# Column 0's gated input moved to GpSimd and a retired column, with a three-part median compare and the gate fold moved into the group norm

A Trainium2 kernel in raw Bass, reviewed for correctness before it was run.

## The reference

~~~python
import numpy as np
import jax
import jax.numpy as jnp
def _softmax(x, axis=-1):
    return jax.nn.softmax(x, axis=axis)
def _gelu(x):
    return jax.nn.gelu(x, approximate=True)
def _silu(x):
    return jax.nn.silu(x)
def _sigmoid(x):
    return jax.nn.sigmoid(x)
def _layernorm(x, axis=-1, eps=1e-05):
    m = jnp.mean(x, axis=axis, keepdims=True)
    v = jnp.var(x, axis=axis, keepdims=True)
    return (x - m) / jnp.sqrt(v + eps)
def _scatter_add(tgt, idx, src, axis=0):
    return tgt.at[idx].add(src)
def _segment_sum(src, seg, n):
    return jax.ops.segment_sum(src, seg, n)
kernel_name = 'mk_conv_preact_d4_conv_nchw2048_r2_3e54d6'
def setup_inputs(seed: int=0):
    np.random.seed(seed)
    _w = jnp.asarray
    def _rec_inputs():
        import jax
        import jax.numpy as jnp
        _gk = jax.random.key(seed)
        x = -7.109e-05 + 0.9999 * jax.random.normal(jax.random.fold_in(_gk, 1), (4, 1024, 32, 32), jnp.float32)
        return x
    x = _rec_inputs()
    def _L0_conv_setup():
        import jax, jax.numpy as jnp
        import numpy as np
        BN_EPS = 1e-05
        key = jax.random.key(seed)
        k1, k2 = jax.random.split(key)
        B, C, H, W = (8, 1024, 32, 32)
        x = jax.random.normal(k1, (B, C, H, W), dtype=jnp.float32)
        cfc_w = jax.random.normal(k2, (C, 3), dtype=jnp.float32) * 0.1
        bn_w = jnp.ones((C,), dtype=jnp.float32)
        bn_b = jnp.zeros((C,), dtype=jnp.float32)
        return {'x': x, 'cfc_w': cfc_w, 'bn_w': bn_w, 'bn_b': bn_b}
    _L0_conv_all = _L0_conv_setup()
    _L0_conv_in = {k: v for k, v in _L0_conv_all.items() if k in ('cfc_w', 'bn_w', 'bn_b')}
    del _L0_conv_all
    def _L1_conv_setup():
        import jax, jax.numpy as jnp
        import numpy as np
        BN_EPS = 1e-05
        key = jax.random.key(seed)
        k1, k2 = jax.random.split(key)
        B, C, H, W = (8, 1024, 32, 32)
        x = jax.random.normal(k1, (B, C, H, W), dtype=jnp.float32)
        cfc_w = jax.random.normal(k2, (C, 3), dtype=jnp.float32) * 0.1
        bn_w = jnp.ones((C,), dtype=jnp.float32)
        bn_b = jnp.zeros((C,), dtype=jnp.float32)
        return {'x': x, 'cfc_w': cfc_w, 'bn_w': bn_w, 'bn_b': bn_b}
    _L1_conv_all = _L1_conv_setup()
    _L1_conv_in = {k: v for k, v in _L1_conv_all.items() if k in ('cfc_w', 'bn_w', 'bn_b')}
    del _L1_conv_all
    def _L2_conv_setup():
        import jax, jax.numpy as jnp
        import numpy as np
        BN_EPS = 1e-05
        key = jax.random.key(seed)
        k1, k2 = jax.random.split(key)
        B, C, H, W = (8, 1024, 32, 32)
        x = jax.random.normal(k1, (B, C, H, W), dtype=jnp.float32)
        cfc_w = jax.random.normal(k2, (C, 3), dtype=jnp.float32) * 0.1
        bn_w = jnp.ones((C,), dtype=jnp.float32)
        bn_b = jnp.zeros((C,), dtype=jnp.float32)
        return {'x': x, 'cfc_w': cfc_w, 'bn_w': bn_w, 'bn_b': bn_b}
    _L2_conv_all = _L2_conv_setup()
    _L2_conv_in = {k: v for k, v in _L2_conv_all.items() if k in ('cfc_w', 'bn_w', 'bn_b')}
    del _L2_conv_all
    def _L3_conv_setup():
        import jax, jax.numpy as jnp
        import numpy as np
        key = jax.random.key(seed)
        k1, k2, k3 = jax.random.split(key, 3)
        N, C, H, W = (4, 1024, 32, 48)
        feature = jax.random.normal(k1, (N, C, H, W), dtype=jnp.float32)
        conv_w = jax.random.normal(k2, (C, C, 1, 9), dtype=jnp.float32) * 0.01
        conv_b = jax.random.normal(k3, (C,), dtype=jnp.float32) * 0.01
        prelu_a = jnp.asarray(0.25, dtype=jnp.float32)
        return {'feature': feature, 'conv_w': conv_w, 'conv_b': conv_b, 'prelu_a': prelu_a}
    _L3_conv_all = _L3_conv_setup()
    _L3_conv_in = {k: v for k, v in _L3_conv_all.items() if k in ('conv_w', 'conv_b', 'prelu_a')}
    del _L3_conv_all
    return {'x': x, 'L0_conv_cfc_w': _L0_conv_in['cfc_w'], 'L0_conv_bn_w': _L0_conv_in['bn_w'], 'L0_conv_bn_b': _L0_conv_in['bn_b'], 'L1_conv_cfc_w': _L1_conv_in['cfc_w'], 'L1_conv_bn_w': _L1_conv_in['bn_w'], 'L1_conv_bn_b': _L1_conv_in['bn_b'], 'L2_conv_cfc_w': _L2_conv_in['cfc_w'], 'L2_conv_bn_w': _L2_conv_in['bn_w'], 'L2_conv_bn_b': _L2_conv_in['bn_b'], 'L3_conv_conv_w': _L3_conv_in['conv_w'], 'L3_conv_conv_b': _L3_conv_in['conv_b'], 'L3_conv_prelu_a': _L3_conv_in['prelu_a']}
def reference(x, L0_conv_cfc_w, L0_conv_bn_w, L0_conv_bn_b, L1_conv_cfc_w, L1_conv_bn_w, L1_conv_bn_b, L2_conv_cfc_w, L2_conv_bn_w, L2_conv_bn_b, L3_conv_conv_w, L3_conv_conv_b, L3_conv_prelu_a):
    import jax
    import jax.numpy as jnp
    def _L0_conv_ref(x, cfc_w, bn_w, bn_b):
        import jax, jax.numpy as jnp
        import numpy as np
        BN_EPS = 1e-05
        b, c, h, w = x.shape
        xf = x.reshape(b, c, h * w)
        mean = jnp.mean(xf, axis=-1)
        mx = jnp.max(xf, axis=-1)
        std = jnp.std(xf, axis=-1, ddof=1)
        u = jnp.stack([mean, mx, std], axis=-1)
        med = jnp.median(u.reshape(b, -1), axis=-1)[:, None, None]
        u = jax.lax.stop_gradient((u - med) ** 3)
        z = jnp.einsum('bck,ck->bc', u, cfc_w)
        z = z / jnp.sqrt(jnp.float32(1.0) + BN_EPS) * bn_w + bn_b
        g = jax.nn.sigmoid(z)
        return x * g[:, :, None, None]
    def _L1_conv_ref(x, cfc_w, bn_w, bn_b):
        import jax, jax.numpy as jnp
        import numpy as np
        BN_EPS = 1e-05
        b, c, h, w = x.shape
        xf = x.reshape(b, c, h * w)
        mean = jnp.mean(xf, axis=-1)
        mx = jnp.max(xf, axis=-1)
        std = jnp.std(xf, axis=-1, ddof=1)
        u = jnp.stack([mean, mx, std], axis=-1)
        med = jnp.median(u.reshape(b, -1), axis=-1)[:, None, None]
        u = jax.lax.stop_gradient((u - med) ** 3)
        z = jnp.einsum('bck,ck->bc', u, cfc_w)
        z = z / jnp.sqrt(jnp.float32(1.0) + BN_EPS) * bn_w + bn_b
        g = jax.nn.sigmoid(z)
        return x * g[:, :, None, None]
    def _L2_conv_ref(x, cfc_w, bn_w, bn_b):
        import jax, jax.numpy as jnp
        import numpy as np
        BN_EPS = 1e-05
        b, c, h, w = x.shape
        xf = x.reshape(b, c, h * w)
        mean = jnp.mean(xf, axis=-1)
        mx = jnp.max(xf, axis=-1)
        std = jnp.std(xf, axis=-1, ddof=1)
        u = jnp.stack([mean, mx, std], axis=-1)
        med = jnp.median(u.reshape(b, -1), axis=-1)[:, None, None]
        u = jax.lax.stop_gradient((u - med) ** 3)
        z = jnp.einsum('bck,ck->bc', u, cfc_w)
        z = z / jnp.sqrt(jnp.float32(1.0) + BN_EPS) * bn_w + bn_b
        g = jax.nn.sigmoid(z)
        return x * g[:, :, None, None]
    def _L3_conv_ref(feature, conv_w, conv_b, prelu_a):
        import jax, jax.numpy as jnp
        import numpy as np
        Wc = conv_w[:, :, 0, 4]
        def step(prev, x_i):
            y = jnp.einsum('oc,nch->noh', Wc, prev) + conv_b[None, :, None]
            y = jnp.where(y >= 0, y, prelu_a * y)
            cur = y + x_i
            return (cur, cur)
        x = jnp.moveaxis(feature, 3, 0)
        _, fwd_rest = jax.lax.scan(step, x[0], x[1:])
        fl = jnp.concatenate([x[0:1], fwd_rest], axis=0)
        _, bwd_rest = jax.lax.scan(step, fl[-1], fl[:-1], reverse=True)
        out = jnp.concatenate([bwd_rest, fl[-1:]], axis=0)
        return jnp.moveaxis(out, 0, 3)
    def _gn(v, G=32, eps=1e-05):
        B_, C_, H_, W_ = v.shape
        g = v.reshape(B_, G, C_ // G, H_, W_)
        m = jnp.mean(g, axis=(2, 3, 4), keepdims=True)
        s = jnp.var(g, axis=(2, 3, 4), keepdims=True)
        return ((g - m) / jnp.sqrt(s + eps)).reshape(v.shape)
    def _ln_c(v, eps=1e-06):
        m = jnp.mean(v, axis=1, keepdims=True)
        s = jnp.var(v, axis=1, keepdims=True)
        return (v - m) / jnp.sqrt(s + eps)
    def _ln_t(v, eps=1e-05):
        m = jnp.mean(v, axis=-1, keepdims=True)
        s = jnp.var(v, axis=-1, keepdims=True)
        return (v - m) / jnp.sqrt(s + eps)
    def _to_tokens(v):
        B_, C_, H_, W_ = v.shape
        return v.reshape(B_, C_, H_ * W_).transpose(0, 2, 1)
    def _from_tokens(t, like):
        B_, C_, H_, W_ = like.shape
        return t.transpose(0, 2, 1).reshape(B_, C_, H_, W_)
    x = x + _L0_conv_ref(_gn(x), L0_conv_cfc_w, L0_conv_bn_w, L0_conv_bn_b)
    x = x + _L1_conv_ref(_gn(x), L1_conv_cfc_w, L1_conv_bn_w, L1_conv_bn_b)
    x = x + _L2_conv_ref(_gn(x), L2_conv_cfc_w, L2_conv_bn_w, L2_conv_bn_b)
    x = x + _L3_conv_ref(_gn(x), L3_conv_conv_w, L3_conv_conv_b, L3_conv_prelu_a)
    return x
_drawn_inputs = setup_inputs
def setup_inputs(seed=0):
    import zlib
    import numpy as np
    out = dict(_drawn_inputs(seed))
    spreads = {'L0_conv_bn_w': (1.0, 0.6),
     'L0_conv_bn_b': (0.0, 0.534),
     'L1_conv_bn_w': (1.0, 0.6),
     'L1_conv_bn_b': (0.0, 0.8),
     'L2_conv_bn_w': (1.0, 0.6),
     'L2_conv_bn_b': (0.0, 0.8)}
    factors = {'L3_conv_conv_b': 8.0}
    for name, (base, spread) in spreads.items():
        noise = np.random.default_rng([zlib.crc32(name.encode()), seed]).standard_normal(out[name].shape)
        drawn = base * np.exp(spread * noise) if base else spread * noise
        out[name] = jnp.asarray(drawn.astype(out[name].dtype))
    for name, factor in factors.items():
        out[name] = (out[name] * factor).astype(out[name].dtype)
    return out
~~~

## The kernel before

This version passed the check below.

~~~python
import concourse.bass as bass
from concourse import mybir
from contextlib import ExitStack
import itertools
def gated_norm_and_column_scan_kernel(nc, x_cols, w_t, gate_params, conv_bias, prelu_slope, out_cols):
    fp32 = mybir.dt.float32
    fp32r = mybir.dt.float32r
    bf16 = mybir.dt.bfloat16
    i32 = mybir.dt.int32
    ALU = mybir.AluOpType
    ACT = mybir.ActivationFunctionType
    AX = mybir.AxisListType
    P, CT, COLS, NH = x_cols.shape
    N = 4
    H = NH // N
    C = CT * P
    PIX = H * COLS
    LAYERS = gate_params.shape[1]
    GROUP = C // 32
    NSTAT = 3
    MEDIAN_RANK = C * NSTAT // 2 - 1
    GN_EPS = 1e-5
    BN_DIV = 1.0 / (1.0 + 1e-5) ** 0.5
    HALF = C // 2
    STEPS = 2 * (COLS - 1)
    SEARCH_LO, SEARCH_WIDTH = -149 / 256, 2.0
    ARY = 8
    ROUNDS = 8
    VALUES = NSTAT * CT
    BIG = 1e30
    WARM_UPS = 11
    ctx = ExitStack()
    with ctx:
        def sb(name, shape, dt=fp32):
            return ctx.enter_context(nc.sbuf_tensor(name, shape, dt))
        def pb(name, shape, dt=fp32):
            return ctx.enter_context(nc.psum_tensor(name, shape, dt))
        def sem(name):
            return ctx.enter_context(nc.semaphore(name))
        x_sb = sb("x_sb", [P, CT, COLS, NH])
        w_hi = sb("w_hi", [P, CT, C], fp32r)
        w_lo = sb("w_lo", [P, CT, C], fp32r)
        stage = sb("stage", [P, CT * NH])
        ident = sb("ident", [P, P])
        a_scale = sb("a_scale", [P, N, CT])
        a_shift = sb("a_shift", [P, N, CT])
        g_scale = sb("g_scale", [P, N, CT])
        g_shift = sb("g_shift", [P, N, CT])
        bias = sb("bias", [P, CT])
        neg_bias = sb("neg_bias", [P, CT])
        slope = sb("slope", [P, 1])
        neg_slope = sb("neg_slope", [P, 1])
        scratch = ExitStack()
        def tmp(name, shape, dt=fp32):
            return scratch.enter_context(nc.sbuf_tensor(name, shape, dt))
        bn_parts = tmp("bn_parts", [P, CT, N, 2, 6])
        half_max = tmp("half_max", [P, 2, N, CT])
        mean_div = tmp("mean_div", [P, N, CT])
        mean_var = tmp("mean_var", [P, N, CT, 2])
        stat = tmp("stat", [P, N, NSTAT, CT])
        unit = tmp("unit", [P, N, NSTAT, CT])
        tall = tmp("tall", [P, N, NSTAT, CT])
        cube = tmp("cube", [P, N, NSTAT + 1, CT])
        less = tmp("less", [P, VALUES * N * ARY], bf16)
        params = tmp("params", [P, LAYERS, NSTAT + 2, CT])
        group_ones = tmp("group_ones", [P, P])
        ones_bf = tmp("ones_bf", [P, P], bf16)
        ones8 = tmp("ones8", [2 * N, P])
        ticks = tmp("ticks", [P, ARY])
        thr = tmp("thr", [P, N * ARY])
        base = tmp("base", [P, N * ARY])
        few = tmp("few", [P, 2, N * ARY])
        cell = tmp("cell", [P, 2, N])
        lo = tmp("lo", [P, N])
        floors = tmp("floors", [P, 2, N])
        spread = tmp("spread", [P, 2, N, VALUES])
        tops = tmp("tops", [P, 2 * N])
        middle = tmp("middle", [2 * N, 1])
        fold = tmp("fold", [2 * N, N])
        halves = tmp("halves", [2 * N, N])
        gmean = tmp("gmean", [P, N, CT])
        rstd = tmp("rstd", [P, 2, N, CT])
        var = tmp("var", [P, 2, N, CT])
        t1 = tmp("t1", [P, 2, N, CT])
        t2 = tmp("t2", [P, 2, N, CT])
        gate = tmp("gate", [P, N, CT])
        grow = tmp("grow", [P, N, CT])
        pull = tmp("pull", [P, N, CT])
        scaled = tmp("scaled", [P, N, CT])
        scratch.close()
        s_hi = sb("s_hi", [P, CT, NH], fp32r)
        s_lo = sb("s_lo", [P, CT, NH], fp32r)
        act_buf = sb("act_buf", [P, HALF])
        ps_prods = pb("ps_prods", [P, 2 * HALF])
        ps_prod = [ps_prods[:, c * HALF:(c + 1) * HALF] for c in range(2)]
        ps_turns = pb("ps_turns", [P, 2 * 512])
        ps_turn = [ps_turns[:, r * 512:(r + 1) * 512] for r in range(2)]
        ps_below = pb("ps_below", [P, 2 * 512])
        ps_group = pb("ps_group", [P, 512])
        ps_count = ps_below[:, 0:512]
        ps_mid = ps_below[:, 512:1024]
        ps_med = pb("ps_med", [P, 512])
        ps_var = ps_med
        x_loaded = [[sem(f"x_loaded{ct}_{b}") for b in range(2)] for ct in range(CT)]
        act_summed = sem("act_summed")
        act_shift_done = sem("act_shift_done")
        params_loaded = sem("params_loaded")
        folded = sem("folded")
        masks_started = sem("masks_started")
        masks_ready = sem("masks_ready")
        w_staged = [sem(f"w_staged{b}") for b in range(2)]
        w_hi_done = sem("w_hi_done")
        w_lo_done = sem("w_lo_done")
        dve_link = sem("dve_link")
        means_asked = sem("means_asked")
        means_given = sem("means_given")
        vars_asked = sem("vars_asked")
        vars_given = sem("vars_given")
        compared = sem("compared")
        counted = sem("counted")
        tops_ready = sem("tops_ready")
        tops_turned = sem("tops_turned")
        median_ready = sem("median_ready")
        median_spread = sem("median_spread")
        logits_ready = sem("logits_ready")
        gates_ready = sem("gates_ready")
        product_done = sem("product_done")
        raw_copied = sem("raw_copied")
        transposed = sem("transposed")
        biased = sem("biased")
        negated = sem("negated")
        above_added = sem("above_added")
        column_added = sem("column_added")
        hi_written = sem("hi_written")
        state_ready = sem("state_ready")
        a_state_read = sem("a_state_read")
        norm_scaled = sem("norm_scaled")
        norm_ready = sem("norm_ready")
        x_again = sem("x_again")
        out_scaled = sem("out_scaled")
        out_shifted = sem("out_shifted")
        out_ready = sem("out_ready")
        out_stored = sem("out_stored")
        block = ctx.enter_context(nc.Block())
        W_LOADS = 2 * CT
        def w_half(tile, h):
            return tile[:, h // 2, (h % 2) * HALF:(h % 2 + 1) * HALF]
        def stage_half(h):
            return stage[:, (h % 2) * HALF:(h % 2 + 1) * HALF]
        def over_rows(v, cts=CT):
            return v[:, :, :].rearrange("p n c -> p c n").unsqueeze(3).broadcast_to([P, cts, N, H])
        def column(w, ct0=0, cts=CT):
            return x_sb[:, ct0:ct0 + cts, bass.ds(w, 1), :].rearrange("p c w m -> p c (w m)")
        def by_image(col):
            return col.rearrange("p c (n h) -> p c n h", n=N)
        waste = [t[:, :].rearrange("p (w h) -> p w h", w=COLS) for t in (ps_prods, ps_turns)]
        def vector_images(ct):
            return 2 - ct % 2
        act_passes = 1 + sum(2 * (N - vector_images(ct)) for ct in range(CT))
        def round_marks(k):
            return ARY if k == ROUNDS - 1 else ARY - 1
        stage_col = stage[:, :].rearrange("p (c m) -> p c m", c=CT)
        @block.sync
        def _(sp):
            for ct in range(CT):
                for b in range(2):
                    cols = slice(b * COLS // 2, (b + 1) * COLS // 2)
                    sp.dma_start(x_sb[:, ct, cols, :], x_cols[:, ct, cols, :]).then_inc(x_loaded[ct][b], 16)
            for h in range(W_LOADS):
                if h >= 2:
                    sp.wait_ge(w_lo_done, h - 1)
                sp.dma_start(stage_half(h), w_half(w_t, h)).then_inc(w_staged[h % 2], 16)
            sp.wait_ge(w_lo_done, W_LOADS)
            sp.dma_start(stage_col, x_cols[:, :, COLS - 1, :]).then_inc(x_again, 16)
            with sp.Fori(0, COLS - 1) as b:
                w = COLS - 1 - b
                sp.compute_val(w)
                sp.wait_ge(out_ready, b + 1)
                sp.dma_start(stage_col, x_cols[:, :, bass.ds(w - 1, 1), :].rearrange("p c w m -> p c (w m)"))\
                    .then_inc(x_again, 16)
                sp.dma_start(out_cols[bass.ds(w, 1)].rearrange("w p (c m) -> p c (w m)", c=CT), column(w))\
                    .then_inc(out_stored, 16)
            for c in range(2):
                half = slice(4 * c, 4 * c + 4)
                sp.wait_ge(out_ready, COLS + c)
                sp.dma_start(out_cols[0].rearrange("p (c m) -> p c m", c=CT)[:, half, :], column(0, 4 * c, 4))\
                    .then_inc(out_stored, 16)
            sp.wait_ge(out_stored, (COLS + 1) * 16)
        @block.gpsimd
        def _(pool):
            pool.memset(ident[:, :], 0.0).then_inc(masks_started, 1)
            pool.memset(group_ones[:, :], 1.0 / GROUP).then_inc(masks_started, 1)
            pool.memset(ones_bf[:, :], 1.0).then_inc(masks_ready, 1)
            pool.memset(ones8[:, :], 1.0).then_inc(masks_ready, 1)
            for j in range(ARY):
                pool.memset(ticks[:, j:j + 1], float(j + 1)).then_inc(masks_ready, 1)
            pool.wait_ge(masks_started, 2)
            pool.affine_select(out=ident[:, :], in_=ident[:, :], compare_op=ALU.not_equal, fill=1.0,
                               base=0, pattern=[[-1, P]], channel_multiplier=1).then_inc(masks_ready, 1)
            quads = P // GROUP
            by_group = group_ones[:, :].rearrange("p (q c) -> p q c", q=quads)
            pool.affine_select(out=by_group, in_=by_group, compare_op=ALU.is_ge, fill=0.0,
                               base=0, pattern=[[-GROUP, quads], [0, GROUP]], channel_multiplier=1)\
                .then_inc(masks_started, 1)
            pool.wait_ge(masks_started, 3)
            pool.affine_select(out=by_group, in_=by_group, compare_op=ALU.is_ge, fill=0.0,
                               base=GROUP - 1, pattern=[[GROUP, quads], [0, GROUP]], channel_multiplier=-1)\
                .then_inc(masks_ready, 1)
            pool.wait_ge(params_loaded, 48)
            pool.tensor_scalar(neg_bias[:, :], bias[:, :], -1.0, 0.0, ALU.mult, ALU.add).then_inc(folded, 1)
            pool.tensor_scalar(neg_slope[:, :], slope[:, :], -1.0, 0.0, ALU.mult, ALU.add).then_inc(folded, 1)
            for layer in range(LAYERS):
                pool.tensor_scalar(params[:, layer, NSTAT, :], params[:, layer, NSTAT, :], BN_DIV, 0.0,
                                   ALU.mult, ALU.add).then_inc(folded, 1)
                pool.wait_ge(folded, 2 * layer + 3)
                pool.tensor_tensor(params[:, layer, 0:NSTAT, :], params[:, layer, 0:NSTAT, :],
                                   params[:, layer, NSTAT, :].unsqueeze(1).broadcast_to([P, NSTAT, CT]),
                                   ALU.mult).then_inc(folded, 1)
            for h in range(W_LOADS):
                pool.wait_ge(w_hi_done, h + 1)
                pool.tensor_tensor(w_half(w_lo, h), stage_half(h), w_half(w_hi, h).bitcast(fp32), ALU.subtract)\
                    .then_inc(w_lo_done, 1)
        MASKS = 2 + ARY + 2
        @block.scalar
        def _(act):
            act.dma_start(params[:, :, :, :], gate_params).then_inc(params_loaded, 16)
            act.dma_start(bias[:, :], conv_bias).then_inc(params_loaded, 16)
            act.dma_start(slope[:, :], prelu_slope.partition_broadcast(P)).then_inc(params_loaded, 16)
            act.wait_ge(masks_ready, 2)
            act.activation(ps_prods[0:2 * N, 0:1], ones8[:, 0:1], ACT.Sigmoid).then_inc(act_summed, 1)
            passes = 1
            def plane_sum(n, ct, func, out, **affine):
                nonlocal passes
                if passes >= 2:
                    act.wait_ge(act_summed, passes - 1)
                act.activation(waste[passes % 2], x_sb[:, ct, :, n * H:(n + 1) * H], func,
                               accum_out=out, **affine).then_inc(act_summed, 1)
                passes += 1
            for ct in range(CT):
                for b in range(2):
                    act.wait_ge(x_loaded[ct][b], 16)
                mine = range(vector_images(ct), N)
                for n in mine:
                    plane_sum(n, ct, ACT.Copy, mean_var[:, n, ct, 0:1], scale=1.0 / PIX)
                act.wait_ge(act_summed, passes)
                act.activation(mean_div[:, mine[0]:N, ct], mean_var[:, mine[0]:N, ct, 0], ACT.Copy,
                               scale=-PIX ** -0.5).then_inc(act_shift_done, 1)
                act.wait_ge(act_shift_done, ct + 1)
                for n in mine:
                    plane_sum(n, ct, ACT.Square, mean_var[:, n, ct, 1:2], scale=PIX ** -0.5,
                              bias=mean_div[:, n, ct:ct + 1])
            w_halves = iter(range(W_LOADS))
            def split_w(count):
                for h in itertools.islice(w_halves, count):
                    act.wait_ge(w_staged[h % 2], 16 * (h // 2 + 1))
                    act.activation(w_half(w_hi, h), stage_half(h), ACT.Copy).then_inc(w_hi_done, 1)
            split_w(W_LOADS // 2)
            for layer in range(LAYERS):
                act.wait_ge(logits_ready, layer + 1)
                act.activation(gate[:, :, :], gate[:, :, :], ACT.Sigmoid).then_inc(gates_ready, 1)
                if layer == 0:
                    split_w(W_LOADS // 2)
            act.wait_ge(params_loaded, 48)
            act.wait_ge(folded, 2)
            with act.Fori(0, STEPS) as i:
                for c in range(2):
                    act.wait_ge(product_done, i * 2 + (c + 1))
                    for r in range(2):
                        half = slice(r * 256, r * 256 + 256)
                        act.wait_ge(column_added, i * 4 + (2 * c + r + 3))
                        act.activation(act_buf[:, half], ps_prod[c][:, half], ACT.Copy).then_inc(raw_copied, 1)
                    for r in range(2):
                        act.wait_ge(transposed, i * 4 + (2 * c + r + 1))
                        for j in range(2):
                            ct = 4 * c + 2 * r + j
                            last = act.activation(act_buf[:, (2 * r + j) * P:(2 * r + j + 1) * P],
                                                  ps_turn[r][:, j * P:(j + 1) * P], ACT.Identity,
                                                  bias=bias[:, ct:ct + 1])
                        last.then_inc(biased, 1)
                        for j in range(2):
                            ct = 4 * c + 2 * r + j
                            last = act.activation(ps_below[:, r * 512 + j * P:r * 512 + (j + 1) * P],
                                                  ps_turn[r][:, j * P:(j + 1) * P], ACT.Relu,
                                                  bias=neg_bias[:, ct:ct + 1], scale=-1.0)
                        last.then_inc(negated, 1)
        @block.tensor
        def _(pe):
            pe.wait_ge(masks_ready, MASKS)
            for layer in range(LAYERS + 1):
                pe.wait_ge(means_asked, layer + 1)
                pe.matmul(ps_group[:, 0:N * CT], group_ones[:, :], stat[:, :, 0, :], start=True, stop=True)\
                    .then_inc(means_given, 1)
                pe.wait_ge(vars_asked, layer + 1)
                pe.matmul(ps_var[:, 0:N * CT], group_ones[:, :], t1[:, 0, :, :].rearrange("p n c -> p (n c)"),
                          start=True, stop=True).then_inc(vars_given, 1)
                if layer == LAYERS:
                    break
                for k in range(ROUNDS):
                    marks = round_marks(k)
                    for s in range(VALUES):
                        if s % (VALUES // 2) == 0:
                            pe.wait_ge(compared, (layer * ROUNDS + k) * 2 + 1 + s // (VALUES // 2))
                        last = pe.matmul(ps_count[:, 0:N * marks], ones_bf[:, :],
                                         less[:, s * N * marks:(s + 1) * N * marks],
                                         start=(s == 0), stop=(s == VALUES - 1))
                    last.then_inc(counted, 1)
                pe.wait_ge(tops_ready, layer + 1)
                pe.matmul(ps_mid[0:2 * N, 0:P], tops[:, :], ident[:, :], start=True, stop=True)\
                    .then_inc(tops_turned, 1)
                pe.wait_ge(median_ready, layer + 1)
                pe.matmul(ps_med[:, 0:N], ones8[:, :], halves[:, :], start=True, stop=True)\
                    .then_inc(median_spread, 1)
            pe.wait_ge(w_lo_done, W_LOADS)
            for _ in range(WARM_UPS):
                pe.matmul(ps_count[:, :], w_hi[:, 0, 0:P], w_hi[:, 0, 0:HALF], start=True, stop=True)
            def unit_products(c, k, between=None):
                w_cols = slice(c * HALF, (c + 1) * HALF)
                pe.matmul(ps_prod[c], s_hi[:, k, :], w_hi[:, k, w_cols], start=(k == 0), stop=False)
                if between:
                    between()
                pe.matmul(ps_prod[c], s_hi[:, k, :], w_lo[:, k, w_cols], start=False, stop=False)
                return pe.matmul(ps_prod[c], s_lo[:, k, :], w_hi[:, k, w_cols],
                                 start=False, stop=(k == CT - 1))
            def turn(r, copies):
                pe.wait_ge(raw_copied, copies)
                for j in range(2):
                    q = 2 * r + j
                    last = pe.transpose(ps_turn[r][:, j * P:(j + 1) * P], act_buf[:, q * P:(q + 1) * P], ident[:, :])
                last.then_inc(transposed, 1)
            def scan_step(i, first):
                for k in range(4):
                    if k % 2 == 0:
                        pe.wait_ge(state_ready, i * 4 + (k // 2 + 1))
                    if k == 1 and not first:
                        unit_products(0, k, lambda: turn(0, i * 4 - 1))
                        turn(1, i * 4)
                    else:
                        unit_products(0, k)
                for k in range(2):
                    unit_products(1, k)
                for k in range(4, CT):
                    if k % 2 == 0:
                        pe.wait_ge(state_ready, i * 4 + (k // 2 + 1))
                    last = unit_products(0, k)
                last.then_inc(product_done, 1)
                unit_products(1, 2)
                unit_products(1, 3, lambda: turn(0, i * 4 + 1)).then_inc(a_state_read, 1)
                turn(1, i * 4 + 2)
                for k in range(4, CT):
                    last = unit_products(1, k)
                last.then_inc(product_done, 1)
            scan_step(0, True)
            scan_step(1, False)
            with pe.Fori(2, STEPS, 2) as i:
                scan_step(i, False)
                scan_step(i + 1, False)
            for r in range(2):
                turn(r, 4 * STEPS - 1 + r)
        @block.vector
        def _(dve):
            links = [0]
            def link(ins):
                links[0] += 1
                ins.then_inc(dve_link, 1)
                dve.wait_ge(dve_link, links[0])
            def rsqrt(out, a, u, v):
                link(dve.tensor_scalar(out.bitcast(i32), a.bitcast(i32), -0.5, float(0x5F3759DF), ALU.mult, ALU.add))
                for _ in range(3):
                    link(dve.tensor_tensor(u, out, out, ALU.mult))
                    link(dve.scalar_tensor_tensor(v, u, -0.5, a, ALU.mult, ALU.mult))
                    link(dve.scalar_tensor_tensor(out, v, 1.5, out, ALU.add, ALU.mult))
            group_var, plane_var = var[:, 0, :, :], var[:, 1, :, :]
            group_rstd, plane_rstd = rstd[:, 0, :, :], rstd[:, 1, :, :]
            for ct in range(CT):
                for b in range(2):
                    dve.wait_ge(x_loaded[ct][b], 16)
                    cols = slice(b * COLS // 2, (b + 1) * COLS // 2)
                    for n in range(vector_images(ct)):
                        last = dve.bn_stats(bn_parts[:, ct, n, b, :], x_sb[:, ct, cols, n * H:(n + 1) * H])
                    if b == 1:
                        link(last)
                        for n in range(vector_images(ct)):
                            dve.bn_aggr(mean_var[:, n, ct, :], bn_parts[:, ct, n, :, :].rearrange("p b s -> p (b s)"))
                    last = dve.tensor_reduce(half_max[:, b, :, ct],
                                             x_sb[:, ct, cols, :].rearrange("p w (n h) -> p n w h", n=N),
                                             AX.XY, ALU.max)
            link(last)
            dve.tensor_tensor(stat[:, :, 1, :], half_max[:, 0, :, :], half_max[:, 1, :, :], ALU.max)
            dve.wait_ge(act_summed, act_passes)
            dve.tensor_copy(stat[:, :, 0, :], mean_var[:, :, :, 0]).then_inc(means_asked, 1)
            dve.tensor_scalar(plane_var, mean_var[:, :, :, 1], PIX / (PIX - 1.0), 1e-30, ALU.mult, ALU.max)
            dve.memset(a_scale[:, :, :], 1.0)
            link(dve.memset(a_shift[:, :, :], 0.0))
            dve.wait_ge(masks_ready, MASKS)
            dve.wait_ge(params_loaded, 48)
            dve.wait_ge(folded, 2 * LAYERS + 2)
            dve.tensor_tensor(fold[:, :], ident[0:2 * N, 0:N], ident[0:2 * N, N:2 * N], ALU.add)
            def group_norm(layer):
                if layer > 0:
                    dve.tensor_tensor(plane_var, stat[:, :, 2, :], stat[:, :, 2, :], ALU.mult)
                dve.wait_ge(means_given, layer + 1)
                means = ps_group[:, 0:N * CT].rearrange("p (n c) -> p n c", n=N)
                link(dve.tensor_tensor(unit[:, :, 0:2, :], stat[:, :, 0:2, :],
                                       means.unsqueeze(2).broadcast_to([P, N, 2, CT]), ALU.subtract))
                link(dve.tensor_tensor(t2[:, 0, :, :], unit[:, :, 0, :], unit[:, :, 0, :], ALU.mult))
                dve.scalar_tensor_tensor(t1[:, 0, :, :], plane_var, (PIX - 1.0) / PIX, t2[:, 0, :, :],
                                         ALU.mult, ALU.add).then_inc(vars_asked, 1)
                dve.tensor_copy(gmean[:, :, :], means)
                dve.wait_ge(vars_given, layer + 1)
                link(dve.tensor_scalar(group_var.rearrange("p n c -> p (n c)"), ps_var[:, 0:N * CT],
                                       GN_EPS, None, ALU.add))
                if layer > 0:
                    rsqrt(group_rstd, group_var, t1[:, 0, :, :], t2[:, 0, :, :])
                else:
                    both = "p a n c -> p (a n c)"
                    rsqrt(*(t[:, :, :, :].rearrange(both) for t in (rstd, var, t1, t2)))
                    link(dve.tensor_tensor(stat[:, :, 2, :], plane_var, plane_rstd, ALU.mult))
            def median(layer):
                values = unit[:, :, :, :].rearrange("p n k c -> p n (k c)")
                def place_marks(out, step, start, k):
                    marks = round_marks(k)
                    nth = ticks[:, 0:marks].unsqueeze(1).broadcast_to([P, N, marks])
                    out = out[:, 0:N * marks].rearrange("p (n t) -> p n t", n=N)
                    if isinstance(start, float):
                        link(dve.tensor_scalar(out, nth, step, start, ALU.mult, ALU.add))
                    else:
                        link(dve.scalar_tensor_tensor(out, nth, step, start[:, :].unsqueeze(2)
                                                      .broadcast_to([P, N, marks]), ALU.mult, ALU.add))
                step = SEARCH_WIDTH / ARY
                dve.memset(lo[:, :], SEARCH_LO)
                place_marks(thr, step, SEARCH_LO, 0)
                for k in range(ROUNDS):
                    marks = round_marks(k)
                    last_round = k == ROUNDS - 1
                    below = less[:, 0:VALUES * N * marks].rearrange("p (s n t) -> p n t s", n=N, t=marks)
                    marked = thr[:, 0:N * marks].rearrange("p (n t) -> p n t", n=N)
                    for part in range(2):
                        vals = slice(part * VALUES // 2, (part + 1) * VALUES // 2)
                        dve.tensor_tensor(below[:, :, :, vals],
                                          values[:, :, vals].unsqueeze(2).broadcast_to([P, N, marks, VALUES // 2]),
                                          marked.unsqueeze(3).broadcast_to([P, N, marks, VALUES // 2]),
                                          ALU.is_lt).then_inc(compared, 1)
                    if k > 0:
                        link(dve.scalar_tensor_tensor(lo[:, :], cell[:, 0, :], step * ARY, lo[:, :],
                                                      ALU.mult, ALU.add))
                    if not last_round:
                        place_marks(base, step / ARY, lo, k + 1)
                    dve.wait_ge(counted, layer * ROUNDS + k + 1)
                    ranks = 2 if last_round else 1
                    for upper in range(ranks):
                        last = dve.tensor_scalar(few[:, upper, 0:N * marks], ps_count[:, 0:N * marks],
                                                 float(MEDIAN_RANK + upper), None, ALU.is_le)
                    link(last)
                    link(dve.tensor_reduce(cell[:, 0:ranks, :], few[:, 0:ranks, 0:N * marks]
                                           .rearrange("p u (n t) -> p u n t", n=N), AX.X, ALU.add))
                    if not last_round:
                        nxt = round_marks(k + 1)
                        image_thr, image_base = (v[:, 0:N * nxt].rearrange("p (n t) -> p n t", n=N)
                                                 for v in (thr, base))
                        link(dve.scalar_tensor_tensor(image_thr, cell[:, 0, :].unsqueeze(2).broadcast_to([P, N, nxt]),
                                                      step, image_base, ALU.mult, ALU.add))
                        step /= ARY
                link(dve.scalar_tensor_tensor(floors[:, :, :], cell[:, :, :], step,
                                              lo[:, :].unsqueeze(1).broadcast_to([P, 2, N]), ALU.mult, ALU.add))
                each = values.unsqueeze(1).broadcast_to([P, 2, N, VALUES])
                link(dve.tensor_tensor(spread[:, :, :, :], each,
                                       floors[:, :, :].unsqueeze(3).broadcast_to([P, 2, N, VALUES]), ALU.is_lt))
                link(dve.scalar_tensor_tensor(spread[:, :, :, :], spread[:, :, :, :], -BIG, each,
                                              ALU.mult, ALU.subtract))
                dve.tensor_reduce(tops[:, :].rearrange("p (u n) -> p u n", u=2), spread[:, :, :, :], AX.X, ALU.max)\
                    .then_inc(tops_ready, 1)
                dve.wait_ge(tops_turned, layer + 1)
                link(dve.tensor_reduce(middle[:, :], ps_mid[0:2 * N, 0:P], AX.X, ALU.max))
                dve.tensor_scalar(halves[:, :], fold[:, :], middle[:, 0:1], -0.5, ALU.mult, ALU.mult)\
                    .then_inc(median_ready, 1)
                dve.wait_ge(median_spread, layer + 1)
            for layer in range(LAYERS):
                dve.tensor_copy(cube[:, :, NSTAT, :],
                                params[:, layer, NSTAT + 1, :].unsqueeze(1).broadcast_to([P, N, CT]))
                group_norm(layer)
                link(dve.tensor_tensor(unit[:, :, 0:2, :], unit[:, :, 0:2, :],
                                       group_rstd.unsqueeze(2).broadcast_to([P, N, 2, CT]), ALU.mult))
                link(dve.tensor_tensor(unit[:, :, 2, :], stat[:, :, 2, :], group_rstd, ALU.mult))
                median(layer)
                link(dve.tensor_tensor(tall[:, :, :, :].rearrange("p n k c -> p n (k c)"),
                                       unit[:, :, :, :].rearrange("p n k c -> p n (k c)"),
                                       ps_med[:, 0:N].unsqueeze(2).broadcast_to([P, N, VALUES]), ALU.subtract))
                dve.tensor_tensor(cube[:, :, 0:NSTAT, :], tall[:, :, :, :], tall[:, :, :, :], ALU.mult)
                weights = params[:, layer, 0:NSTAT, :].unsqueeze(1).broadcast_to([P, N, NSTAT, CT])
                link(dve.tensor_tensor(tall[:, :, :, :], tall[:, :, :, :], weights, ALU.mult))
                link(dve.tensor_tensor(cube[:, :, 0:NSTAT, :], cube[:, :, 0:NSTAT, :], tall[:, :, :, :], ALU.mult))
                dve.tensor_reduce(gate[:, :, :], cube[:, :, :, :].rearrange("p n k c -> p n c k"), AX.X, ALU.add)\
                    .then_inc(logits_ready, 1)
                dve.wait_ge(gates_ready, layer + 1)
                link(dve.tensor_tensor(tall[:, :, :, :], unit[:, :, :, :],
                                       gate[:, :, :].unsqueeze(2).broadcast_to([P, N, NSTAT, CT]), ALU.mult))
                dve.tensor_tensor(stat[:, :, :, :], stat[:, :, :, :], tall[:, :, :, :], ALU.add)\
                    .then_inc(means_asked, 1)
                dve.tensor_tensor(grow[:, :, :], gate[:, :, :], group_rstd, ALU.mult)
                link(dve.tensor_tensor(pull[:, :, :], a_shift[:, :, :], gmean[:, :, :], ALU.subtract))
                dve.tensor_tensor(scaled[:, :, :], a_scale[:, :, :], grow[:, :, :], ALU.mult)
                link(dve.tensor_tensor(pull[:, :, :], pull[:, :, :], grow[:, :, :], ALU.mult))
                dve.tensor_tensor(a_scale[:, :, :], a_scale[:, :, :], scaled[:, :, :], ALU.add)
                link(dve.tensor_tensor(a_shift[:, :, :], a_shift[:, :, :], pull[:, :, :], ALU.add))
            group_norm(LAYERS)
            dve.tensor_tensor(g_scale[:, :, :], a_scale[:, :, :], group_rstd, ALU.mult)
            link(dve.tensor_tensor(pull[:, :, :], a_shift[:, :, :], gmean[:, :, :], ALU.subtract))
            link(dve.tensor_tensor(g_shift[:, :, :], pull[:, :, :], group_rstd, ALU.mult))
            def norm_column(w, count):
                dve.tensor_tensor(by_image(column(w)), by_image(column(w)), over_rows(g_scale), ALU.mult)\
                    .then_inc(norm_scaled, 1)
                dve.wait_ge(norm_scaled, count + 1)
                dve.tensor_tensor(by_image(column(w)), by_image(column(w)), over_rows(g_shift), ALU.add)\
                    .then_inc(norm_ready, 1)
            def state_high(w, ct0, nth):
                dve.wait_ge(column_added, nth)
                dve.tensor_scalar(s_hi[:, ct0:ct0 + 2, :], column(w, ct0, 2), 1.0, None, ALU.mult)\
                    .then_inc(hi_written, 1)
            def state_low(w, ct0, nth):
                dve.wait_ge(hi_written, nth)
                dve.tensor_tensor(s_lo[:, ct0:ct0 + 2, :], column(w, ct0, 2),
                                  s_hi[:, ct0:ct0 + 2, :].bitcast(fp32), ALU.subtract).then_inc(state_ready, 1)
            def scan_step(i, w, last=False):
                for c in range(2):
                    def add_above(r):
                        y = act_buf[:, r * 256:(r + 1) * 256].rearrange("p (c m) -> p c m", c=2)
                        col = column(w, 4 * c + 2 * r, 2)
                        dve.wait_ge(biased, i * 4 + (2 * c + r + 1))
                        dve.scalar_tensor_tensor(col, y, 0.0, col, ALU.max, ALU.add).then_inc(above_added, 1)
                    def add_below(r):
                        below = ps_below[:, r * 512:r * 512 + 256].rearrange("p (c m) -> p c m", c=2)
                        col = column(w, 4 * c + 2 * r, 2)
                        dve.wait_ge(above_added, i * 4 + (2 * c + r + 1))
                        dve.wait_ge(negated, i * 4 + (2 * c + r + 1))
                        dve.scalar_tensor_tensor(col, below, neg_slope[:, 0:1], col, ALU.mult, ALU.add)\
                            .then_inc(column_added, 1)
                    nth = i * 4 + (2 * c + 5)
                    add_above(0)
                    add_below(0)
                    add_above(1)
                    if not last:
                        if c == 0:
                            dve.wait_ge(a_state_read, i + 1)
                        state_high(w, 4 * c, nth)
                        state_low(w, 4 * c, nth)
                    add_below(1)
                    if not last:
                        state_high(w, 4 * c + 2, nth + 1)
                        state_low(w, 4 * c + 2, nth + 1)
                    else:
                        half = slice(4 * c, 4 * c + 4)
                        col = column(w, 4 * c, 4)
                        dve.wait_ge(column_added, nth + 1)
                        dve.tensor_tensor(col, col, stage_col[:, half, :], ALU.add).then_inc(out_ready, 1)
            def gated_column(nth):
                dve.wait_ge(x_again, nth * 16)
                dve.tensor_tensor(by_image(stage_col), by_image(stage_col), over_rows(a_scale), ALU.mult)\
                    .then_inc(out_scaled, 1)
                dve.wait_ge(out_scaled, nth)
                dve.tensor_tensor(by_image(stage_col), by_image(stage_col), over_rows(a_shift), ALU.add)\
                    .then_inc(out_shifted, 1)
            def output_column(w, nth, pairs):
                dve.wait_ge(state_ready, pairs)
                dve.wait_ge(out_shifted, nth)
                dve.tensor_tensor(column(w), column(w), stage_col, ALU.add).then_inc(out_ready, 1)
            for q in range(4):
                pair = by_image(column(0, 2 * q, 2))
                scale, shift = (v[:, :, 2 * q:2 * q + 2].rearrange("p n c -> p c n").unsqueeze(3)
                                .broadcast_to([P, 2, N, H]) for v in (g_scale, g_shift))
                link(dve.tensor_tensor(pair, pair, scale, ALU.mult))
                dve.tensor_tensor(pair, pair, shift, ALU.add).then_inc(column_added, 1)
                state_high(0, 2 * q, q + 1)
                state_low(0, 2 * q, q + 1)
            norm_column(1, 0)
            with dve.Fori(0, COLS - 2) as i:
                dve.wait_ge(norm_ready, i + 1)
                scan_step(i, i + 1)
                norm_column(i + 2, i + 1)
            dve.wait_ge(norm_ready, COLS - 1)
            scan_step(COLS - 2, COLS - 1)
            gated_column(1)
            output_column(COLS - 1, 1, 4 * COLS)
            with dve.Fori(0, COLS - 2) as b:
                w = COLS - 2 - b
                dve.compute_val(w)
                scan_step(b + (COLS - 1), w)
                gated_column(b + 2)
                output_column(w, b + 2, (b + COLS) * 4 + 4)
            gated_column(COLS)
            dve.wait_ge(out_shifted, COLS)
            scan_step(STEPS - 1, 0, last=True)
def kernel(x, L0_conv_cfc_w, L0_conv_bn_w, L0_conv_bn_b, L1_conv_cfc_w, L1_conv_bn_w, L1_conv_bn_b,
           L2_conv_cfc_w, L2_conv_bn_w, L2_conv_bn_b, L3_conv_conv_w, L3_conv_conv_b, L3_conv_prelu_a):
    import numpy as np
    import concourse.bacc as bacc
    from concourse.bass_utils import run_bass_kernel_spmd
    x = np.asarray(x)
    n, c, h, w = x.shape
    p, ct = 128, c // 128
    x_cols = np.ascontiguousarray(x.reshape(n, ct, p, h, w).transpose(2, 1, 4, 0, 3)).reshape(p, ct, w, n * h)
    w_t = np.ascontiguousarray(np.asarray(L3_conv_conv_w)[:, :, 0, 4].T.reshape(ct, p, c).transpose(1, 0, 2))
    by_tile = lambda v: np.asarray(v).reshape(ct, p, -1).transpose(1, 2, 0)
    gates = np.ascontiguousarray(np.stack([
        np.concatenate([by_tile(a), by_tile(b), by_tile(d)], axis=1)
        for a, b, d in ((L0_conv_cfc_w, L0_conv_bn_w, L0_conv_bn_b),
                        (L1_conv_cfc_w, L1_conv_bn_w, L1_conv_bn_b),
                        (L2_conv_cfc_w, L2_conv_bn_w, L2_conv_bn_b))], axis=1))
    bias = np.ascontiguousarray(by_tile(L3_conv_conv_b)[:, 0, :])
    slope = np.asarray(L3_conv_prelu_a).reshape(1)
    nc = bacc.Bacc("TRN2", target_bir_lowering=False, num_devices=1)
    arrays = {"x_cols": x_cols, "w_t": w_t, "gates": gates, "conv_bias": bias, "prelu_slope": slope}
    args = [nc.dram_tensor(name, a.shape, mybir.dt.from_np(a.dtype), kind="ExternalInput").ap()
            for name, a in arrays.items()]
    out = nc.dram_tensor("out_cols", (w, p, ct * n * h), mybir.dt.float32, kind="ExternalOutput").ap()
    gated_norm_and_column_scan_kernel(nc, *args, out)
    got = run_bass_kernel_spmd(nc, [arrays], core_ids=[0]).results[0]["out_cols"]
    return np.ascontiguousarray(got.reshape(w, p, ct, n, h).transpose(3, 2, 1, 4, 0)).reshape(n, c, h, w)
~~~

## The change

The change shortens the vector engine's critical path. The last gated column is reloaded into x_sb's column 31 once that column has been stored, and GpSimd scales and shifts it while the final scan steps run. The median's compare is cut into three parts of 10, 8 and 6 values so that TensorE can count earlier parts sooner. The affine fold of each gate moves into the next group norm's wait for variances, which also removes the `gmean` copy.

~~~diff
--- before.py
+++ after.py
@@ -26,8 +26,9 @@
     SEARCH_LO, SEARCH_WIDTH = -149 / 256, 2.0
     ARY = 8
     ROUNDS = 8
     VALUES = NSTAT * CT
+    PARTS = [0, 10, 18]
     BIG = 1e30
     WARM_UPS = 11
     ctx = ExitStack()
     with ctx:
@@ -77,9 +78,8 @@
         tops = tmp("tops", [P, 2 * N])
         middle = tmp("middle", [2 * N, 1])
         fold = tmp("fold", [2 * N, N])
         halves = tmp("halves", [2 * N, N])
-        gmean = tmp("gmean", [P, N, CT])
         rstd = tmp("rstd", [P, 2, N, CT])
         var = tmp("var", [P, 2, N, CT])
         t1 = tmp("t1", [P, 2, N, CT])
         t2 = tmp("t2", [P, 2, N, CT])
@@ -136,8 +136,11 @@
         a_state_read = sem("a_state_read")
         norm_scaled = sem("norm_scaled")
         norm_ready = sem("norm_ready")
         x_again = sem("x_again")
+        gates_folded = sem("gates_folded")
+        spare_scaled = sem("spare_scaled")
+        spare_ready = sem("spare_ready")
         out_scaled = sem("out_scaled")
         out_shifted = sem("out_shifted")
         out_ready = sem("out_ready")
         out_stored = sem("out_stored")
@@ -159,8 +162,9 @@
         act_passes = 1 + sum(2 * (N - vector_images(ct)) for ct in range(CT))
         def round_marks(k):
             return ARY if k == ROUNDS - 1 else ARY - 1
         stage_col = stage[:, :].rearrange("p (c m) -> p c m", c=CT)
+        spare_col = column(COLS - 1)
         @block.sync
         def _(sp):
             for ct in range(CT):
                 for b in range(2):
@@ -171,16 +175,20 @@
                     sp.wait_ge(w_lo_done, h - 1)
                 sp.dma_start(stage_half(h), w_half(w_t, h)).then_inc(w_staged[h % 2], 16)
             sp.wait_ge(w_lo_done, W_LOADS)
             sp.dma_start(stage_col, x_cols[:, :, COLS - 1, :]).then_inc(x_again, 16)
-            with sp.Fori(0, COLS - 1) as b:
+            with sp.Fori(0, COLS - 2) as b:
                 w = COLS - 1 - b
                 sp.compute_val(w)
                 sp.wait_ge(out_ready, b + 1)
                 sp.dma_start(stage_col, x_cols[:, :, bass.ds(w - 1, 1), :].rearrange("p c w m -> p c (w m)"))\
                     .then_inc(x_again, 16)
                 sp.dma_start(out_cols[bass.ds(w, 1)].rearrange("w p (c m) -> p c (w m)", c=CT), column(w))\
                     .then_inc(out_stored, 16)
+            sp.wait_ge(out_stored, (COLS - 2) * 16)
+            sp.dma_start(spare_col, x_cols[:, :, 0, :]).then_inc(x_again, 16)
+            sp.wait_ge(out_ready, COLS - 1)
+            sp.dma_start(out_cols[1].rearrange("p (c m) -> p c m", c=CT), column(1)).then_inc(out_stored, 16)
             for c in range(2):
                 half = slice(4 * c, 4 * c + 4)
                 sp.wait_ge(out_ready, COLS + c)
                 sp.dma_start(out_cols[0].rearrange("p (c m) -> p c m", c=CT)[:, half, :], column(0, 4 * c, 4))\
@@ -219,8 +227,15 @@
             for h in range(W_LOADS):
                 pool.wait_ge(w_hi_done, h + 1)
                 pool.tensor_tensor(w_half(w_lo, h), stage_half(h), w_half(w_hi, h).bitcast(fp32), ALU.subtract)\
                     .then_inc(w_lo_done, 1)
+            pool.wait_ge(gates_folded, 1)
+            pool.wait_ge(x_again, COLS * 16)
+            pool.tensor_tensor(by_image(spare_col), by_image(spare_col), over_rows(a_scale), ALU.mult)\
+                .then_inc(spare_scaled, 1)
+            pool.wait_ge(spare_scaled, 1)
+            pool.tensor_tensor(by_image(spare_col), by_image(spare_col), over_rows(a_shift), ALU.add)\
+                .then_inc(spare_ready, 1)
         MASKS = 2 + ARY + 2
         @block.scalar
         def _(act):
             act.dma_start(params[:, :, :, :], gate_params).then_inc(params_loaded, 16)
@@ -297,10 +312,10 @@
                     break
                 for k in range(ROUNDS):
                     marks = round_marks(k)
                     for s in range(VALUES):
-                        if s % (VALUES // 2) == 0:
-                            pe.wait_ge(compared, (layer * ROUNDS + k) * 2 + 1 + s // (VALUES // 2))
+                        if s in PARTS:
+                            pe.wait_ge(compared, (layer * ROUNDS + k) * len(PARTS) + PARTS.index(s) + 1)
                         last = pe.matmul(ps_count[:, 0:N * marks], ones_bf[:, :],
                                          less[:, s * N * marks:(s + 1) * N * marks],
                                          start=(s == 0), stop=(s == VALUES - 1))
                     last.then_inc(counted, 1)
@@ -404,9 +419,13 @@
                                        means.unsqueeze(2).broadcast_to([P, N, 2, CT]), ALU.subtract))
                 link(dve.tensor_tensor(t2[:, 0, :, :], unit[:, :, 0, :], unit[:, :, 0, :], ALU.mult))
                 dve.scalar_tensor_tensor(t1[:, 0, :, :], plane_var, (PIX - 1.0) / PIX, t2[:, 0, :, :],
                                          ALU.mult, ALU.add).then_inc(vars_asked, 1)
-                dve.tensor_copy(gmean[:, :, :], means)
+                if layer > 0:
+                    link(dve.tensor_tensor(pull[:, :, :], pull[:, :, :], grow[:, :, :], ALU.mult))
+                    dve.tensor_tensor(a_scale[:, :, :], a_scale[:, :, :], scaled[:, :, :], ALU.add)
+                    link(dve.tensor_tensor(a_shift[:, :, :], a_shift[:, :, :], pull[:, :, :], ALU.add))
+                link(dve.tensor_tensor(pull[:, :, :], a_shift[:, :, :], means, ALU.subtract))
                 dve.wait_ge(vars_given, layer + 1)
                 link(dve.tensor_scalar(group_var.rearrange("p n c -> p (n c)"), ps_var[:, 0:N * CT],
                                        GN_EPS, None, ALU.add))
                 if layer > 0:
@@ -433,13 +452,13 @@
                     marks = round_marks(k)
                     last_round = k == ROUNDS - 1
                     below = less[:, 0:VALUES * N * marks].rearrange("p (s n t) -> p n t s", n=N, t=marks)
                     marked = thr[:, 0:N * marks].rearrange("p (n t) -> p n t", n=N)
-                    for part in range(2):
-                        vals = slice(part * VALUES // 2, (part + 1) * VALUES // 2)
+                    for start, end in zip(PARTS, PARTS[1:] + [VALUES]):
+                        vals = slice(start, end)
                         dve.tensor_tensor(below[:, :, :, vals],
-                                          values[:, :, vals].unsqueeze(2).broadcast_to([P, N, marks, VALUES // 2]),
-                                          marked.unsqueeze(3).broadcast_to([P, N, marks, VALUES // 2]),
+                                          values[:, :, vals].unsqueeze(2).broadcast_to([P, N, marks, end - start]),
+                                          marked.unsqueeze(3).broadcast_to([P, N, marks, end - start]),
                                           ALU.is_lt).then_inc(compared, 1)
                     if k > 0:
                         link(dve.scalar_tensor_tensor(lo[:, :], cell[:, 0, :], step * ARY, lo[:, :],
                                                       ALU.mult, ALU.add))
@@ -495,17 +514,12 @@
                 link(dve.tensor_tensor(tall[:, :, :, :], unit[:, :, :, :],
                                        gate[:, :, :].unsqueeze(2).broadcast_to([P, N, NSTAT, CT]), ALU.mult))
                 dve.tensor_tensor(stat[:, :, :, :], stat[:, :, :, :], tall[:, :, :, :], ALU.add)\
                     .then_inc(means_asked, 1)
-                dve.tensor_tensor(grow[:, :, :], gate[:, :, :], group_rstd, ALU.mult)
-                link(dve.tensor_tensor(pull[:, :, :], a_shift[:, :, :], gmean[:, :, :], ALU.subtract))
+                link(dve.tensor_tensor(grow[:, :, :], gate[:, :, :], group_rstd, ALU.mult))
                 dve.tensor_tensor(scaled[:, :, :], a_scale[:, :, :], grow[:, :, :], ALU.mult)
-                link(dve.tensor_tensor(pull[:, :, :], pull[:, :, :], grow[:, :, :], ALU.mult))
-                dve.tensor_tensor(a_scale[:, :, :], a_scale[:, :, :], scaled[:, :, :], ALU.add)
-                link(dve.tensor_tensor(a_shift[:, :, :], a_shift[:, :, :], pull[:, :, :], ALU.add))
             group_norm(LAYERS)
-            dve.tensor_tensor(g_scale[:, :, :], a_scale[:, :, :], group_rstd, ALU.mult)
-            link(dve.tensor_tensor(pull[:, :, :], a_shift[:, :, :], gmean[:, :, :], ALU.subtract))
+            dve.tensor_tensor(g_scale[:, :, :], a_scale[:, :, :], group_rstd, ALU.mult).then_inc(gates_folded, 1)
             link(dve.tensor_tensor(g_shift[:, :, :], pull[:, :, :], group_rstd, ALU.mult))
             def norm_column(w, count):
                 dve.tensor_tensor(by_image(column(w)), by_image(column(w)), over_rows(g_scale), ALU.mult)\
                     .then_inc(norm_scaled, 1)
@@ -550,9 +564,10 @@
                     else:
                         half = slice(4 * c, 4 * c + 4)
                         col = column(w, 4 * c, 4)
                         dve.wait_ge(column_added, nth + 1)
-                        dve.tensor_tensor(col, col, stage_col[:, half, :], ALU.add).then_inc(out_ready, 1)
+                        dve.wait_ge(spare_ready, 1)
+                        dve.tensor_tensor(col, col, spare_col[:, half, :], ALU.add).then_inc(out_ready, 1)
             def gated_column(nth):
                 dve.wait_ge(x_again, nth * 16)
                 dve.tensor_tensor(by_image(stage_col), by_image(stage_col), over_rows(a_scale), ALU.mult)\
                     .then_inc(out_scaled, 1)
@@ -585,10 +600,8 @@
                 dve.compute_val(w)
                 scan_step(b + (COLS - 1), w)
                 gated_column(b + 2)
                 output_column(w, b + 2, (b + COLS) * 4 + 4)
-            gated_column(COLS)
-            dve.wait_ge(out_shifted, COLS)
             scan_step(STEPS - 1, 0, last=True)
 def kernel(x, L0_conv_cfc_w, L0_conv_bn_w, L0_conv_bn_b, L1_conv_cfc_w, L1_conv_bn_w, L1_conv_bn_b,
            L2_conv_cfc_w, L2_conv_bn_w, L2_conv_bn_b, L3_conv_conv_w, L3_conv_conv_b, L3_conv_prelu_a):
     import numpy as np
~~~

## The check

The check is the build for the chip, then a run in the instruction-level simulator with its race detector on. The run must end, and the outputs must be finite and agree with the reference within bounds. The ways it can end:

A. it passes
B. a data race: two accesses to the same memory (SBUF, PSUM or DRAM) that nothing orders, a PSUM bank conflict among them
C. a semaphore race: a wait that different increments can meet, or an increment or clear that is not ordered with a wait and can change what the wait sees
D. deadlock or hang: instructions wait on each other for ever, whether the build finds the cycle, the simulator stops, or the run times out
E. NaN or inf turns up in an output or on the way
F. wrong values: finite, but they differ from the reference by more than the check allows
G. a read of memory that was never written or still holds another tile's data, or an access out of bounds
H. the build refuses the kernel: no space, an operand or instruction that the hardware rules do not allow, or a check of the builder such as low-precision accumulation
I. the chip stops the program with an error

## The review, before the run

**Median parts.** VALUES is 24, so the parts are 0–9, 10–17 and 18–23. DVE increments `compared` three times per round. PE waits for `(layer * ROUNDS + k) * len(PARTS) + PARTS.index(s) + 1` at s = 0, 10 and 18, so the counts agree. `less` is rewritten only after `counted` for the previous round. Safe.

**Gate fold.** `grow` is now linked, and that link also covers the earlier `stat` update, which `plane_var` reads next. `scaled` is unlinked, but the links on `unit` and `t2` come before `a_scale` uses it. `pull * grow`, `a_scale + scaled`, `a_shift + pull` and the new `pull` keep the old arithmetic. At layer 0, `a_shift` is a linked zero memset and `pull` is written before any read. Safe.

**PSUM.** `pull` reads `means` in `ps_group` while PE writes `ps_var`, which is another bank. PE next writes `ps_group` after a later `means_asked`. Only one operand is in PSUM. Safe.

**Scratch overlay.** Dropping `gmean` moves later temporaries down 128 bytes under `act_buf`. ACT first writes `act_buf` after `product_done`, which follows every DVE read of scratch. `a_scale` and `a_shift`, which GpSimd reads late, are persistent. Space shrinks slightly.

**spare_col data.** Column 31 is stored on the first trip. The reload follows `sp.wait_ge(out_stored, (COLS - 2) * 16)`, which is 480: all 30 stores issued so far. That closes the write-after-read. GpSimd waits for `gates_folded` and `x_again` at 512, and orders its two operations with `spare_scaled`. DVE waits for `spare_ready`. The operand shapes match `norm_column`. Safe.

**Ends and deadlock.** SP's loop makes 30 trips, w = 31 to 2. Stores total 30 + 1 + 2 = 33 = COLS + 1. `out_ready` reaches 31 for column 1, then 32 and 33. The spare load needs only `out_ready` 30, so the final scan step can get `spare_ready`. No cycle.

**x_again, the least trusted place.** The first load takes it to 16 and the 30 loop loads take it to 496. The spare load takes it to 512. On DVE's last loop trip (b = 29), `gated_column(31)` waits for 496 and then reads `stage`.

Load 31 (column 1 into `stage`) is issued on SP's trip b = 29, just before the store of column 2. After that trip SP waits for `out_stored` alone, then issues `sp.dma_start(spare_col, x_cols[:, :, 0, :]).then_inc(x_again, 16)`. Nothing waits for load 31 itself, and DVE need not have passed its wait for 496.

Two DMAs can therefore be in flight on one semaphore. Starting from 480, fifteen increments of load 31 and one of the spare load also make 496. The Trainium skill's "DMA: Bandwidth & Descriptors" says that completion is not FIFO per issuing engine and asks for one semaphore per in-flight slot. The finished store of column 2 therefore proves nothing about load 31.

Before the change each next load waited for `out_ready`, which follows DVE's wait for the previous load, so only one `x_again` load was ever outstanding. Elsewhere the kernel keeps loads apart with `x_loaded[ct][b]` and `w_staged[h % 2]`, and `params_loaded` and `out_stored` are waited on only at the total issued. This is the one partial wait that a second, concurrent DMA can help meet. The wait for 512 on GpSimd is a total and is sound.

In simulated time load 31 probably lands well before the spare load, so the values would likely be right. The objection is one of ordering. A detector that treated one queue's DMAs as finishing in order would let it through.

**Numerics.** Unchanged apart from the engine that handles one column.

Chances: A 31%, B 8%, C 54%, D 2%, E 1%, F 1%, G 1%, H 2%, I 0%.

Forecast: C

## The result

The version passed the check.

## Which parts matter

Each of these was run through the same check:

- the change without its part at lines 175 to 183 (from `with sp.Fori(0, COLS - 1) as b:`) of the kernel before: gave wrong values ("output 0 (4, 1024, 32, 32): relative error 6.446e-01 (under 2e-2 is asked for); farthest at (0, 451, 13, 0): -121.7524185180664 for 8.410383224487305")
- the change without its part at lines 223 to 302 (from `MASKS = 2 + ARY + 2`) of the kernel before: failed with a data race ("RaceCondition: Single-core race (core 0) / READ(less) without proper synchronization with prior op WRITE(less) which is DVE instruction #81, but this READ is only synchronized with DVE instructions through #80. / Prior Instruction I-1517 : DVE TensorTensor out=[dt.bfloat16@less_set+280:[[768, 128], [1, 28], [28, 8]]] in=[dt.float32@unit_set+10:[[96, 128], [24, 4], [0, 7], [1, 8]], dt.float32@thr_set:[[32, 128], [1, 28], [0, 8]]] op=AluOpType.is_lt  update:S[compared]++1")

## Why

**`x_again`.** The doubtful place is `sp.dma_start(spare_col, x_cols[:, :, 0, :]).then_inc(x_again, 16)`. DVE may not yet have passed its wait for 496 in `gated_column(31)`.

Count the loads on this semaphore. The one before the loop gives 16, and the 30 loop trips bring it to 496. On the last trip (b = 29) SP issues load 31 into `stage` and then the store of column 2. Next comes `sp.wait_ge(out_stored, (COLS - 2) * 16)`, which is 480, the total of all 30 stores issued so far. It is therefore not a partial wait.

The Trainium skill's "DMA: Bandwidth & Descriptors" says that each DMA engine posts its increment as a strongly ordered write. Such a write lands only after every earlier write from that engine. As written, load 31 and the store of column 2 both have 128 partitions outermost, so by that page's rule each uses all 16 engines. The store's sixteen increments thus come after load 31's data and increments on every engine.

So `x_again` stands at 496 before the spare load is issued, and only the intended loads can meet the wait for 496. Without the `out_stored` wait, two loads could have been open on one semaphore (not run).

The check raised nothing here. The detector's own rule is not printed. The first part-run gives a hint: with the old SP loop, no `out_stored` wait stands between the store of column 31 and GpSimd's writes to that column, yet wrong values were reported and no race. That fits a detector that credits order along SP's queue, but does not prove it.

**The reused column.** The wait for 480 also covers the store of column 31, so the reload cannot overwrite bytes still being read. GpSimd waits for `x_again` at 512, which is all 32 loads, and for `gates_folded`. `spare_scaled` orders its two operations, and DVE waits for `spare_ready`.

The first part-run decides that the SP part is needed. The old loop also brings `x_again` to 512, but its last load goes to `stage`. GpSimd then scales column 31's finished output and DVE adds that to column 0. The farthest error, at (0, 451, 13, 0), lies in column 0.

**The median's parts.** DVE increments `compared` three times a round. PE waits with `len(PARTS)` and `PARTS.index(s)` at s = 0, 10 and 18.

The second part-run puts back the old waits at s = 0 and 12. In the first round, PE could then read values 10 and 11 after a wait for 1 only. The report names the write at `less_set+280`; 280 is 10 × 28, the start of the second part with seven marks for four images. It says the read is ordered only through the preceding DVE instruction. That run stops there and says nothing about the GpSimd work.

**The gate fold.** `link(dve.tensor_tensor(grow[:, :, :], gate[:, :, :], group_rstd, ALU.mult))` also covers the `stat` update before `plane_var` reads it. `scaled` is covered by the later links on `unit` and `t2`. `pull` reads `means` in `ps_group` and is linked before the next `means_asked` lets PE overwrite that bank. No run above removes this part alone.

**Counts at the end.** Stores total 30 + 1 + 2 = 33, which is COLS + 1. The spare load needs `out_ready` 30 and the 30 stores, none of which waits for the last scan step, so that step can receive `spare_ready`.

## On a chip

The order of load 31 before the spare load rests on the skill page's strongly ordered increments and on both the load and the later store using all 16 engines, which follows from their 128-partition shapes in the code. No chip run is shown, so neither that order nor any gain in time is confirmed there.

## The review in hindsight

The forecast of C was wrong. The step that failed is "The finished store of column 2 therefore proves nothing about load 31."

It took the rule that completion is not FIFO per issuing engine without its condition. The page's example is a later k = 1 DMA after an earlier k = 16 one. Here the later store has 128 partitions on both sides, as has the load, so every engine that carries load 31 also posts one of the store's increments, and posts it later.

The review had already counted that 480 is all 30 stores issued so far, and that load 31 goes out just before the store of column 2. Joining those two facts to the engine count would have shown that "fifteen increments of load 31 and one of the spare load" cannot occur by the page's rule: the spare load is not issued until all sixteen of load 31 have landed.

The review also said that a detector treating one queue's DMAs as finishing in order would let this through, yet put 54% on C. Its findings on the three-part compare, the gate fold, the reuse of column 31 and the end counts agree with the runs.

## What to carry to other kernels

When two DMAs share a semaphore, ask first whether they can be in flight together: look for a full-count wait before the second, even one on another semaphore. On one HWDGE queue, a later DMA's full count covers an earlier DMA only if the later one uses every engine the earlier one used, so work out k from the shapes before calling it ordered or unordered. When a producer's work is cut into a new number of parts, recount the consumer's wait values and where they stand; old waits here gave a race on the second part.
